# A change to a kernel

A Trainium2 kernel in raw Bass. Each change is traced through the code before it is run; then its result is given, and at the end why.

## The inputs

From the reference program:

~~~python
kernel_name = 'mk_xattn_ffn_d2_seqx_r4_8ab025'
~~~

The reference program's inputs, by name, type and shape:

~~~text
x: float32 [32, 112, 256]
ctx_1024: float32 [32, 375, 256]
L0_xattn_Wq: float32 [256, 1024]
L0_xattn_Wk: float32 [256, 1024]
L0_xattn_Wv: float32 [256, 1024]
L0_xattn_Wo: float32 [1024, 256]
L0_xattn_bo: float32 [256]
L0_ffn_w1: float32 [1024, 256]
L0_ffn_conv_w: float32 [1024, 1, 3]
L0_ffn_conv_b: float32 [1024]
L0_ffn_w2: float32 [256, 1024]
L1_xattn_Wq: float32 [256, 256]
L1_xattn_Wk: float32 [256, 256]
L1_xattn_Wv: float32 [256, 256]
L1_xattn_Wo: float32 [256, 256]
L1_xattn_q_norm_w: float32 [16]
L1_xattn_k_norm_w: float32 [16]
L1_ffn_w1: float32 [1024, 256]
L1_ffn_b1: float32 [1024]
L1_ffn_w2: float32 [256, 1024]
L1_ffn_b2: float32 [256]
~~~

## The kernel

This version passes the check below. Parts that the changes do not touch are left out, as marked.

~~~python
from contextlib import ExitStack
import numpy as np
import concourse.bass as bass
from concourse import mybir
F32 = mybir.dt.float32
F32R = mybir.dt.float32r
BF16 = mybir.dt.bfloat16
ALU = mybir.AluOpType
ACT = mybir.ActivationFunctionType
AX_X = mybir.AxisListType.X
P = 128
ROUND = 12582912.0
# ... lines 13 to 19 left out
class Steps:
# ... lines 21 to 30 left out
    def link(self, eng, ins):
        self.n += 1
        ins.then_inc(self.sem, 1)
        done = self.n if self.round is None else self.round * self.per + (self.base + self.n)
        eng.wait_ge(self.sem, done)
def xattn_ffn_kernel(nc, A, x3_dram, out):
    B, T, D = A["x"].shape
    S = A["ctx"].shape[2]
    INNER = A["wq0"].shape[1]
    F = A["f0w1T"].shape[1]
    H = 16
    DH0 = INNER // H
    DH1 = D // H
    DC = D // P
    IC = INNER // P
    FC = F // P
    KT = 3
    SK = S // KT
    SE = S + S % 2
    HT = 4
    SPLIT = 3
    assert SK * KT == S and SK <= P and IC == 8 and FC == 8 and DC == 2 and HT * T <= 512
# ... lines 53 to 56 left out
    assert B * D <= IC * SE + KT * INNER + 3 * KT * D and NCH * DC * CW <= 4 * DC * INNER
    G = H
    PAIRS = H // 2
    HEADS1 = [8 * c + n for c in range(DC) for n in (0, 4, 2, 6, 1, 5, 3, 7)]
    with ExitStack() as ctx:
        def sb(name, shape, dt=F32):
            return ctx.enter_context(nc.sbuf_tensor(name, shape, dt))
        def sem(name):
            return ctx.enter_context(nc.semaphore(name))
        ps = ctx.enter_context(nc.psum_tensor("ps", [P, 4, 512], F32))
        pt = ctx.enter_context(nc.psum_tensor("pt", [P, 2, 512], F32))
        pa = ctx.enter_context(nc.psum_tensor("pa", [P, 2, 512], F32))
        pt_b0, pt_b1 = (pt[:, n, :].bitcast(BF16) for n in range(2))
        pa_b0 = pa[:, 0, :].bitcast(BF16)
# ... lines 71 to 74 left out
        nhalf = sb("nhalf", [P, KT * H])
# ... lines 76 to 79 left out
        ropk = sb("ropk", [SK, KT, 2, DH1])
        nwq = sb("nwq", [T, 2, DH1])
        nwk = sb("nwk", [SK, 2, DH1])
# ... lines 83 to 120 left out
        k0_size, v0_size, k1_size = IC * SE, KT * INNER, KT * D
        room = sb("room", [P, k0_size + v0_size + 3 * k1_size])
        kT0 = room[:, 0:k0_size].rearrange("p (c s) -> p c s", c=IC)
        v0 = room[:, k0_size:k0_size + v0_size].rearrange("p (k n) -> p k n", k=KT)
        k1, k1a, k1b = (room[0:SK, k0_size + v0_size + n * k1_size:k0_size + v0_size + (n + 1) * k1_size]
                        .rearrange("p (k d) -> p k d", k=KT) for n in range(3))
# ... lines 127 to 139 left out
        probT = sb("probT", [SK, 8, KT, T])
# ... lines 141 to 146 left out
        oT = sb("oT", [P, IC, T], F32R)
        oT1 = sb("oT1", [P, DC, T])
# ... lines 149 to 169 left out
        krs = sb("krs", [SK, 3, KT * H])
# ... lines 171 to 174 left out
        v1 = sb("v1", [SK, KT, H // 2, 4, DH1])
# ... lines 176 to 184 left out
        outc = flat(probT)[0:T, 0:CH * D].rearrange("p (c d) -> p c d", c=CH)
# ... lines 186 to 188 left out
        hrel = [stage[n % 2][:, n // 2 * 2 * CW:(n // 2 + 1) * 2 * CW].rearrange("p (c n) -> p c n", c=2)
                for n in range(4)]
        hq3 = [flat(room, BF16)[:, n:n + HT * CW].rearrange("p (f n) -> p f n", f=HT)
               for room, n in ((q_room, 0), (q_room, HT * CW), (hp, 0), (hq3_room, 0))]
        hidden_a = [ps[:, 0:2, 0:CW], ps[:, 2:4, 0:CW], pt[:, 0:2, 0:CW]]
        hidden_b = hidden_a[0:2]
        mxh = flat(th)[:, 0:NCH * FC].rearrange("p (c f) -> p c f", f=FC)
        row2 = flat(th)[0:T, NCH * FC:NCH * FC + 2 * D].rearrange("p (n d) -> p n d", n=2)
        dg2 = flat(z)[:, 2 * B:2 * B + 2 * D].rearrange("p (n d) -> p n d", n=2)
        stage_half, hi_half, lo_half = ([v[:, :, n * INNER // 2:(n + 1) * INNER // 2] for n in range(2)]
                                        for v in (stage[0].rearrange("p (c n) -> p c n", c=DC), wk0[0], wk0[1]))
        names = (
# ... lines 201 to 207 stand in the diff
            "k1_sq k1_var k1_rope k1T_ready k1T_sb wo1_ready x3_ready x3_out dve_steps pool_steps "
            "dve_end wT_ready wT_sb rstd3 g_ready g_used x3_in x3_last scales3 xn3_ready xq3_ready xq3T_ready xq3T_sb hA_ready "
            "hA_max row_ready row_sb hB_ready hB_relu hB_q o3_ready o3_scaled x3b_ready o3_sum o3_low o3_high"
        ).split()
        s = {n: sem(n) for n in names}
        block = ctx.enter_context(nc.Block())
        AHEAD = 2
        ROWS = ((0, 64), (64, T))
        LEAD = 4
        def v0_bank(i):
            return (ps[0:SK, 1, :], ps[0:SK, 2, :], ps[0:SK, 3, :], ps[0:SK, 3, :], pt[0:SK, 1, :], pa[0:SK, 0, :])[i]
        OPENING, MIDDLE, CLOSING = range(3)
        def pair_of(i, part):
            if part == OPENING:
                return 0, i
            if part == CLOSING:
                return 1, i
            if i < LEAD:
                return 0, i
# ... lines 227 to 232 stand in the diff
        def _(sp):
            def load_w(dst, src, name):
                sp.dma_start(dst, src).then_inc(s[name], 16)
            def load_ctx(k):
                sp.dma_start(craw[:], A["ctx"][k].rearrange("(c p) s -> p c s", p=P)).then_inc(s["ctx_in"], 16)
            def load_x(k):
                sp.dma_start(xin[:], A["x"][k]).then_inc(s["x_in"], 16)
            wk0_half = [A["wk0"].rearrange("(c p) n -> p c n", p=P)[:, :, n * INNER // 2:(n + 1) * INNER // 2] for n in range(2)]
            load_w(stage_half[0], wk0_half[0], "wk0_in")
            load_ctx(0)
            load_w(stage_half[1], wk0_half[1], "wk0b_in")
            load_w(ident[:], A["ident"], "ident_ready")
# ... lines 245 to 263 left out
            def next_inputs(k):
# ... lines 265 to 267 left out
                sp.wait_ge(s["xbo_ready"], k)
# ... lines 269 to 281 left out
            def load_rows(first, end, name):
                sp.dma_start(x3_all[:, first:end, :], x3_rows[:, first:end, :]).then_inc(s[name], 16)
            sp.wait_ge(s["x3_out"], 16 * (B - 1) + 16)
            sp.wait_ge(s["pv"], at(0, CLOSING, B - 1))
# ... lines 286 to 300 left out
        def _(pe):
            TERMS = [(l, r, c) for l, r in ((1, 0), (0, 1), (0, 0)) for c in range(DC)]
            def exact3(dst, left, right, first=0, end=len(TERMS)):
                for n, (l, r, c) in list(enumerate(TERMS))[first:end]:
# ... lines 305 to 313 left out
            def k0_terms(j, first=0, end=len(TERMS)):
                return exact3(ps[:, (j + 1) % 4, 0:SE], lambda l, c: wk0[l][:, c, j * P:(j + 1) * P],
                              lambda r, c: cT[r][:, c, :], first, end)
            def v0_proj(k, pieces):
                for i in pieces:
                    if i < 3:
                        pe.wait_ge(s["k0_sb"], k * IC + (i + 5))
                    elif i == 3:
                        pe.wait_ge(s["v0_sb"], k * 6 + 3)
                    v0_terms(i).then_inc(s["v0_ready"], 1)
            def v0_terms(i, first=0, end=len(TERMS)):
                t, half = i // 2, i % 2
                return exact3(v0_bank(i), lambda l, c: cT[l][:, c, t * SK:(t + 1) * SK],
                              lambda r, c: wv0[r][:, c, half * 512:(half + 1) * 512], first, end)
# ... lines 328 to 333 left out
            def q0_proj(k, g, heads=range(HT)):
# ... lines 335 to 340 left out
                if HT - 1 in heads:
                    last.then_inc(s["q0_ready"], 1)
            def scores(i, part, b):
                layer, p = pair_of(i, part)
                if part != OPENING or i >= 2:
                    pe.wait_ge(s["exped"], at(i - 1, part, b))
                j = p - (IC - SPLIT)
                if layer == 0 and part == MIDDLE and j >= 0:
                    pe.wait_ge(s["k0_lo"], b * (SPLIT + 1) + (SPLIT + 1))
# ... lines 350 to 354 left out
                    last.then_inc(s["scores"], 1)
                    return
                if layer == 1 and p >= HT:
# ... lines 358 to 361 left out
                            last = pe.matmul(ps[0:T, 2 * (i % 2) + n, 0:SE], q[rows, h % 4, :], k1_split[rows, e, :],
                                             start=(e == 1), stop=(e == 0 and q is q1_hi))
                    last.then_inc(s["scores"], 1)
                    return
                for n in range(2):
                    if layer == 0:
                        r = DH0 * n
                        q, k = q0[r:r + DH0, p, :], kT0[r:r + DH0, p, 0:S]
                    else:
                        h = HEADS1[2 * p + n]
                        r = 64 * (h % 8 // 4)
                        q, k = q1[r:r + 64, h % 4, :], kT1[r:r + 64, 0, 0:S]
# ... lines 374 to 379 stand in the diff
                    pe.wait_ge(s["normed"], 2 * at(i, part, b) + 2)
                    pe.matmul(pt[:, 0, 511:512], identb[0:64, :], identb[0:64, 0:1], start=True, stop=True)
                    for n in range(2):
# ... lines 383 to 399 stand in the diff
                p = pair_of(i, part)[1]
                pe.wait_ge(s["pT_even"], at(i + 1, part, b))
                pe.wait_ge(s["pT_odd"], at(i + 1, part, b))
                for t in range(KT):
                    for n in range(2):
                        r = DH0 * n
                        h = 2 * p + n
                        last = pe.matmul(pa[r:r + DH0, p // HT, (p % HT) * T:(p % HT + 1) * T],
                                         v0[0:SK, t, h * DH0:(h + 1) * DH0], probT[:, 2 * (i % 4) + n, t, :],
                                         start=(t == 0), stop=(t == KT - 1))
                last.then_inc(s["pv"], 1)
            def values1(i, part, b):
                p = pair_of(i, part)[1]
                pe.wait_ge(s["pT_even"], at(i + 2, part, b))
                pe.wait_ge(s["pT_odd"], at(i + 2, part, b))
                for t in range(KT):
                    for n in range(4):
                        pair, odd = HEADS1[2 * p + n] // 2, HEADS1[2 * p + n] % 2
                        r = 32 * (pair % 4)
                        vals = v1[:, t, pair, 2 * odd:2 * odd + 2, :].rearrange("p a e -> p (a e)")
                        last = pe.matmul(pa[r:r + 32, 1, (pair // 4) * T:(pair // 4 + 1) * T], vals,
                                         probT[:, (2 * (i % 4) + n) % 8, t, :],
                                         start=(odd == 0 and t == 0), stop=(odd == 1 and t == KT - 1))
                last.then_inc(s["pv"], 2)
            def kv1_proj(b, t):
# ... lines 425 to 436 stand in the diff
                    if half == 1 and o is oT_lo:
                        pe.wait_ge(s["o_lo"], b * 2 + 2)
                    for j in range(HT * half, HT * half + HT):
                        last = pe.matmul(pa[0:T, 0, 0:D], o[:, j, :], w[:, j, :], start=(j == 0 and w is wo0_lo),
                                         stop=(j == IC - 1 and o is oT_lo))
                if half == 1:
                    last.then_inc(s["wo_ready"], 1)
            def query_turn(b, c):
                pe.wait_ge(s["q1_norm"], b * DC + (c + 1))
                pe.transpose(pa[:, 1, c * T:(c + 1) * T], q1b[:, c * P:(c + 1) * P], ident[0:T, 0:T])\
                    .then_inc(s["q1T_ready"], 1)
            def attention(part, b):
                count = G if part == MIDDLE else PAIRS
                for i in range(count):
                    if part == MIDDLE and pair_of(i + AHEAD, part) == (1, 0):
                        pe.wait_ge(s["q1_sb"], b + 1)
                    if part != OPENING and pair_of(i + AHEAD, part) == (1, HT):
                        pe.wait_ge(s["k1_lo"], b * 2 + 2)
                    if i + AHEAD < count:
                        scores(i + AHEAD, part, b)
                    if part == MIDDLE and i == 0:
                        pe.wait_ge(s["q1_rope"], b + 1)
                        pe.wait_ge(s["q1_sq"], b + 1)
                        v0_proj(b + 1, [5])
                        query_turn(b, 0)
                    if part == MIDDLE and i == 1:
                        pe.wait_ge(s["v0_sb"], b * 6 + 11)
                    if i >= 1:
                        turn(i - 1, part, b)
                    if part == MIDDLE and i == 3:
                        query_turn(b, 1)
# ... lines 468 to 474 stand in the diff
                        pe.wait_ge(s["v0_sb"], 6)
                    if i >= 3 and i % 2 == 1 and pair_of(i - 3, part)[0] == 0:
                        values0(i - 3, part, b)
                        values0(i - 2, part, b)
                    if i >= 3 and pair_of(i - 3, part) in ((1, 0), (1, 2), (1, 4), (1, 6)):
                        values1(i - 3, part, b)
                    if part != CLOSING and i >= count - 2:
                        k = 0 if part == OPENING else b + 1
                        if i == count - 2:
                            pe.wait_ge(s["exped"], at(count - 1, part, b))
                            if part == OPENING:
                                pe.wait_ge(s["w_lo"], 4)
                                pe.wait_ge(s["late_in"], 64)
                        kv1_proj(k, i - (count - 2))
                if part != CLOSING:
                    pe.wait_ge(s["exped"], at(count, part, b))
                    kv1_proj(k, 2)
                if part == MIDDLE:
                    wo1_product(b)
                turn(count - 1, part, b)
                if part == CLOSING:
                    values1(PAIRS - 2, part, b)
                    wo1_product(b)
                else:
                    values0(count - 2, part, b)
                    if part == OPENING:
                        pe.wait_ge(s["wo0_lo"], 1)
                    wo0_product(k, 0)
            def rest(b, last_batch):
                values0(G - 1, MIDDLE, b - 1)
                if not last_batch:
                    pe.wait_ge(s["kv1_sb"], b * KT + KT)
# ... lines 507 to 523 left out
                pe.matmul(pa[:, 1, 0:T], ones[0:T, :], diag[:], start=True, stop=True).then_inc(s["rb_ready"], 1)
# ... lines 525 to 527 left out
                for j in range(FC):
                    for c in range(DC):
                        last = pe.matmul(pt[:, j // HT, (j % HT) * T:(j % HT + 1) * T], f0w1[:, c, j * P:(j + 1) * P],
# ... lines 531 to 540 left out
                for j in range(FC):
                    if j % HT == 0:
                        pe.wait_ge(s["y_ready"], b * 2 + (j // HT + 1))
                    last = pe.transpose(pa[0:T, j // HT, (j % HT) * P:(j % HT + 1) * P], th[:, j, :], ident[:])
# ... lines 545 to 561 left out
                for c in range(DC):
                    for t in range(KT):
                        last = pe.transpose(pa[:, c, t * SK:(t + 1) * SK], k1b[:, t, c * P:(c + 1) * P],
                                            ident[0:SK, 0:SK])
                    last.then_inc(s["k1T_ready"], 1)
                for j in range(FC):
                    if j % HT == 0:
                        pe.wait_ge(s["hqT_sb"], b * 2 + (j // HT + 1))
                    last = pe.matmul(pt[0:T, 0, 0:D], hqT[:, j, :], f0w2[:, j, :], start=(j == 0), stop=(j == FC - 1))
                last.then_inc(s["ffn_ready"], 1)
                if not last_batch:
                    pe.wait_ge(s["q0_sb"], b * 2 + 3)
                    scores(0, MIDDLE, b)
# ... lines 575 to 578 left out
                for c in range(DC):
                    last = pe.transpose(pt[:, 0, c * T:(c + 1) * T], xn[:, c * P:(c + 1) * P], ident[0:T, 0:T])
# ... lines 581 to 585 left out
                for c in range(DC):
                    last = pe.matmul(pa[0:T, 0, 0:D], xn2T[:, c, :], wq1[:, c, :], start=(c == 0), stop=(c == DC - 1))
                last.then_inc(s["q1_ready"], 1)
                if not last_batch:
                    v0_terms(4, 0, 2)
                    pe.wait_ge(s["v0_sb"], b * 6 + 10)
                    pe.wait_ge(s["q0_sb"], b * 2 + 4)
                    scores(1, MIDDLE, b)
                    v0_terms(4, 2).then_inc(s["v0_ready"], 1)
                else:
# ... lines 596 to 601 left out
                    for i in range(AHEAD):
                        scores(i, CLOSING, b)
            def idle_products(count, bank):
                for _ in range(count):
                    pe.matmul(bank, wv0[0][:, 0, 0:P], cT[0][:, 0, :], start=True, stop=True)
            def weight_sum(n):
                pe.wait_ge(s["wsum_ready"], n + 1)
                pe.matmul(pa[:, 1, n:n + 1], ones[:], wmean[:, n:n + 1], start=True, stop=True)\
# ... lines 610 to 627 left out
            pe.wait_ge(s["q0_sb"], 2)
            pe.wait_ge(s["v0_sb"], 5)
            for i in range(AHEAD):
                scores(i, OPENING, 0)
            idle_products(12, pt[:, 0, 0:SE])
            attention(OPENING, 0)
            pe.wait_ge(s["w_quant"], 2)
            with pe.Fori(0, B - 1) as b:
                rest(b, False)
                attention(MIDDLE, b)
            rest(B - 1, True)
            attention(CLOSING, B - 1)
# ... lines 640 to 650 left out
            pe.transpose(pt[0:1, 0, 0:T], t8[0:T, 0, 0:1], ident[0:T, 0:T]).then_inc(s["g_ready"], 1)
            pe.wait_ge(s["g_used"], 2)
            pe.matmul(pt[:, 1, 0:1], ones[0:1, :], t8[0:1, 1, 0:1], start=True, stop=True).then_inc(s["g_ready"], 1)
# ... lines 654 to 680 left out
            idle_products(14, pa[:, 1, 0:SE])
            pe.wait_ge(s["g_used"], 3)
            pe.transpose(pt[0:1, 0, 0:P], t8[:, 2, 0:1], ident[:]).then_inc(s["g_ready"], 1)
            pe.wait_ge(s["g_used"], 4)
            pe.matmul(pt[:, 1, 0:1], ones[0:1, :], t8[0:1, 3, 0:1], start=True, stop=True).then_inc(s["g_ready"], 1)
# ... lines 686 to 690 left out
            def second(c, n):
# ... lines 692 to 695 left out
                dst = (pt if n < 2 else pa)[0:T, n % 2, 0:D]
# ... lines 697 to 705 left out
            for n in range(2):
                last = pe.matmul(pa[0:T, n, 0:D], ones[:, 0:T], dg2[:, n, :], start=True, stop=True)
            last.then_inc(s["row_ready"], 1)
            pe.wait_ge(s["row_sb"], 2)
            for c in range(NCH):
                for n in range(4):
                    if n < 3 and c + 1 < NCH:
                        hidden_again(c + 1, n + 1)
                    elif n == 3 and c + 2 < NCH:
# ... lines 715 to 717 left out
        def _(act):
            def copy(dst, src):
                return act.activation(dst, src, ACT.Copy)
            def ctx_hi(k):
                act.wait_ge(s["ctx_in"], k * 16 + 16)
                copy(cT[0][:, :, 0:S], craw[:]).then_inc(s["cT_hi"], 1)
            def k0_copy(k, pieces):
                for j in pieces:
                    act.wait_ge(s["k0_ready"], k * IC + (j + 1))
                    copy(kT0[:, j, :], ps[:, (j + 1) % 4, 0:SE]).then_inc(s["k0_sb"], 1)
            def x0_copy(k):
                act.wait_ge(s["xT0_ready"], k + 1)
                copy(xn0T[:], ps[:, 0, 0:DC * T].rearrange("p (c t) -> p c t", c=DC)).then_inc(s["xT0_sb"], 1)
            def v0_copy(k, pieces):
                for i in pieces:
                    act.wait_ge(s["v0_ready"], k * 6 + (i + 1))
                    copy(v0[0:SK, i // 2, (i % 2) * 512:(i % 2 + 1) * 512], v0_bank(i))\
                        .then_inc(s["v0_sb"], 1)
            def turned(i, part, b):
                if by_rows(i, part):
                    act.wait_ge(s["pT"], 2 * at(i, part, b) + 2)
                    copy(probT[:, 2 * (i % 4):2 * (i % 4) + 2, :, 0:64],
                         pt[0:SK, 0, 0:2 * KT * 64].rearrange("p (n k t) -> p n k t", n=2, k=KT))\
# ... lines 741 to 747 stand in the diff
                act.wait_ge(s["maxed"], at(i + 1, part, b))
                if part != OPENING or i >= 4:
                    act.wait_ge(s["pT"], 2 * at(i - 3, part, b))
                for n in range(2):
                    g = layer * H + 2 * p + n
                    ins = act.activation(prob(i, n), ps[0:T, 2 * (i % 2) + n, 0:S], ACT.Exp, bias=nmx[:, g:g + 1],
                                         accum_out=rsum[:, g:g + 1])
                ins.then_inc(s["exped"], 1)
            def weight_shift(n):
                act.wait_ge(s["w_clip"], n + 1)
                act.activation(flat((f0w1, f0w2)[n], BF16), stage[1 - n], ACT.Identity, bias=whole[:, 1:2])\
                    .then_inc(s["w_quant"], 1)
            def kv1_copy(b, t):
                act.wait_ge(s["kv1_ready"], b * KT + (t + 1))
                copy(k1[:, t, :], ps[0:SK, t, 0:D])
                act.activation(k1a[:, t, :], ps[0:SK, t, 0:D], ACT.Square)
                copy(v1[:, t, :, 0:4:3, :], ps[0:SK, t, D:2 * D].rearrange("p (j o e) -> p j o e", o=2, e=DH1))\
                    .then_inc(s["kv1_sb"], 1)
            def attention(part, b):
                count = G if part == MIDDLE else PAIRS
                k = 0 if part == OPENING else b + 1
                for i in range(count):
                    if part == OPENING and i in (1, 5):
                        weight_shift(i // 5)
                    if part == OPENING and i == 3:
                        weight_round(1)
                    if part == OPENING and i == 6:
                        act.wait_ge(s["wo0_in"], 16)
# ... lines 776 to 785 stand in the diff
                        exps(i + AHEAD, part, b)
                        if part == MIDDLE and i == 0:
                            v0_copy(b + 1, [5])
                        if part == MIDDLE and i == 3:
# ... lines 790 to 795 stand in the diff
                if part != CLOSING:
                    kv1_copy(k, 2)
                else:
                    o1_copy(part, b)
            def query_upper(b):
                act.wait_ge(s["q0_sb"], b * 2 + 4)
                copy(q0_hi[:], q0[:, IC - SPLIT:IC, :]).then_inc(s["k0_hi"], 1)
            def key_upper(b, j):
                act.wait_ge(s["k0_sb"], b * IC + 2 * IC)
                copy(k0_split[j][:, 0, :], kT0[:, IC - SPLIT + j, :]).then_inc(s["k0_hi"], 1)
            def key1_upper(b):
                act.wait_ge(s["k1T_sb"], b * DC + DC)
                copy(k1_split[:, 0, :], kT1[:, 1, :]).then_inc(s["k1_hi"], 1)
            def query_copies(b):
                act.wait_ge(s["q1T_ready"], b * DC + DC)
# ... lines 811 to 819 stand in the diff
                act.wait_ge(s["pv"], at(G, MIDDLE, b - 1))
                copy(oT[:, HT:IC, :], pa[:, 1, 0:HT * T].rearrange("p (j t) -> p j t", j=HT)).then_inc(s["o_sb"], 1)
                if not last_batch:
                    k0_copy(b + 1, range(0, 4))
                act.wait_ge(s["xqT_ready"], b + 1)
                copy(xqT[:], pt_b0[:, 0:DC * T].rearrange("p (c t) -> p c t", c=DC)).then_inc(s["xqT_sb"], 1)
                act.wait_ge(s["rb_ready"], b + 1)
                copy(rb[:], pa[:, 1, 0:T]).then_inc(s["rb_sb"], 1)
                if not last_batch:
                    k0_copy(b + 1, [4])
                for j in range(FC):
                    if j % HT == 0:
# ... lines 832 to 846 left out
                act.activation(hr[:, F // 2:F], pa[0:T, 1, :], ACT.Copy, scale=am[:, 4:5]).then_inc(s["hr_ready"], 1)
# ... lines 848 to 851 left out
                for n, bank in enumerate((pt_b0, pt_b1)):
                    act.wait_ge(s["hqT_ready"], b * 2 + (n + 1))
                    copy(hqT[:, HT * n:HT * n + HT, :], bank[:, 0:HT * T].rearrange("p (c t) -> p c t", c=HT))\
                        .then_inc(s["hqT_sb"], 1)
                for c in range(DC):
                    act.wait_ge(s["k1T_ready"], b * DC + (c + 1))
                    copy(kT1[:, c, 0:S], pa[:, c, 0:S]).then_inc(s["k1T_sb"], 1)
# ... lines 859 to 863 left out
                copy(xn2T[:], pt[:, 0, 0:DC * T].rearrange("p (c t) -> p c t", c=DC)).then_inc(s["xn2T_sb"], 1)
                if not last_batch:
                    exps(0, MIDDLE, b)
                act.wait_ge(s["q1_read"], b + 1)
                act.activation(qsq, pa[0:T, 0, 0:D], ACT.Square, scale=st[:, 2, 2:3]).then_inc(s["q1_sq"], 1)
                if not last_batch:
                    exps(1, MIDDLE, b)
                    v0_copy(b + 1, [4])
                else:
                    query_copies(b)
                    for i in range(AHEAD):
                        exps(i, CLOSING, b)
# ... lines 876 to 880 left out
            copy(hi_half[0], stage_half[0]).then_inc(s["w_hi"], 1)
# ... lines 882 to 884 left out
            copy(hi_half[1], stage_half[1]).then_inc(s["w_hi"], 1)
            act.wait_ge(s["wv0_in"], 16)
            copy(flat(wv0[0], F32R), stage[1]).then_inc(s["w_hi"], 1)
            k0_copy(0, range(4))
            act.wait_ge(s["wkv1_in"], 16)
            copy(flat(wkv1[0], F32R), stage[0][:, 0:DC * 2 * D]).then_inc(s["w_hi"], 1)
# ... lines 891 to 896 left out
            for i in range(AHEAD):
                exps(i, OPENING, 0)
            attention(OPENING, 0)
            with act.Fori(0, B - 1) as b:
                rest(b, False)
                attention(MIDDLE, b)
            rest(B - 1, True)
            attention(CLOSING, B - 1)
            for n, w in enumerate((f1w1, f1w2)):
                for c in range(DC):
                    act.wait_ge(s["wT_ready"], 2 * n + c + 1)
                    src = ps[:, 2 * n + c, :].bitcast(BF16)
                    if n == 0:
                        copy(w[:, c, :], src).then_inc(s["wT_sb"], 1)
                    else:
                        copy(w[:, :, c * P:(c + 1) * P], src.rearrange("p (f d) -> p f d", f=FC))\
# ... lines 913 to 919 left out
            def xqT3_copy(c):
                act.wait_ge(s["xq3T_ready"], c + 1)
                copy(xqT3[:, bass.ds(c, 1), :, :].rearrange("p a d n -> p (a d) n"),
# ... lines 923 to 948 left out
            copy(row2[:], pa[0:T, 0:2, 0:D]).then_inc(s["row_sb"], 1)
# ... lines 950 to 953 left out
        def _(dve):
# ... lines 955 to 957 left out
            def q0_copy(k, g):
                dve.wait_ge(s["q0_ready"], k * 2 + (g + 1))
                dve.tensor_scalar(q0[:, HT * g:HT * g + HT, :],
                                  ps[:, g + 1, 0:HT * T].rearrange("p (j t) -> p j t", j=HT),
                                  DH0 ** -0.5, None, ALU.mult).then_inc(s["q0_sb"], 1)
            def carry_wait():
                dve.tensor_copy(am[:, 7:8], nhalf[0:T, 0:1])
            def moments(src, n, k):
                link(dve.bn_stats(st[:, n, 2:8], src))
                carry_wait()
                dve.bn_aggr(st[:, n, 0:2], st[:, n, 2:8]).then_inc(s[f"var{n}"], 1)
            def normalise(dst, src, n, k):
                dve.wait_ge(s[f"rstd{n}"], k + 1)
                return dve.tensor_scalar(dst, src, st[:, n, 0:1], st[:, n, 2:3], ALU.subtract, ALU.mult)
            def centre(dst, src, n, k):
                dve.wait_ge(s[f"var{n}"], k + 1)
                link(dve.tensor_scalar(dst, src, st[:, n, 0:1], None, ALU.subtract))
            def turned(i, part, b):
# ... lines 976 to 986 stand in the diff
                g = layer * H + 2 * p
                dve.wait_ge(s["scores"], at(i + 1, part, b))
                top = dve.tensor_reduce(nmx[:, g:g + 2], ps[0:T, 2 * (i % 2):2 * (i % 2) + 2, 0:S], AX_X, ALU.max,
                                        negate=True)
                top.then_inc(s["maxed"], 1)
            def row_sum(i, part, b):
                layer, p = pair_of(i, part)
                g = layer * H + 2 * p
                dve.wait_ge(s["exped"], at(i + 1, part, b))
                dve.reciprocal(rinv[:, g:g + 2], rsum[:, g:g + 2]).then_inc(s["recip"], 1)
            def query_masks(b):
                dve.wait_ge(s["q1T_ready"], b * DC + 1)
                dve.tensor_tensor(q1[:], pa[:, 1, 0:T].unsqueeze(1).to_broadcast([P, 4, T]),
                                  mask1[:].unsqueeze(2).to_broadcast([P, 4, T]), ALU.mult).then_inc(s["q1_sb"], 1)
            def key1_rest(b):
                dve.wait_ge(s["k1T_sb"], b * DC + DC)
                dve.wait_ge(s["k1_hi"], b + 1)
                dve.tensor_tensor(k1_split[:, 1, :], kT1[:, 1, :], k1_split[:, 0, :].bitcast(F32), ALU.subtract)\
                    .then_inc(s["k1_lo"], 1)
            def query1_rest(b):
                dve.wait_ge(s["q1T_ready"], b * DC + DC)
                dve.wait_ge(s["q1_sb_act"], b + 1)
                for m in range(4):
                    ins = dve.scalar_tensor_tensor(q1_lo[:, m, :], pa[:, 1, T:2 * T], mask1[:, m:m + 1],
                                                   q1_hi[:, m, :].bitcast(F32), ALU.mult, ALU.subtract)
                ins.then_inc(s["k1_lo"], 1)
# ... lines 1013 to 1017 left out
            def query_scale(b, c):
                dve.wait_ge(s["q1_rope"], b + 1)
                dve.wait_ge(s["q1_rstd"], b * DC + (c + 1))
                half = q1b[:, c * P:(c + 1) * P].rearrange("p (h e) -> p h e", e=DH1)
                dve.tensor_tensor(half, half, qrs[:, 2, 8 * c:8 * c + 8].unsqueeze(2).to_broadcast([T, 8, DH1]),
                                  ALU.mult).then_inc(s["q1_norm"], 1)
            def query_rest(b):
                dve.wait_ge(s["k0_hi"], b * (SPLIT + 1) + (SPLIT + 1))
                dve.wait_ge(s["q0_sb"], b * 2 + 4)
                dve.tensor_tensor(q0_lo[:], q0[:, IC - SPLIT:IC, :], q0_hi[:].bitcast(F32), ALU.subtract)\
                    .then_inc(s["k0_lo"], 1)
            def key_rest(b, j):
                dve.wait_ge(s["k0_hi"], b * (SPLIT + 1) + (j + 1))
# ... lines 1031 to 1037 stand in the diff
            def k1_squares(b, t):
                dve.wait_ge(s["kv1_sb"], b * KT + (t + 1))
                dve.tensor_reduce(krs[:, 0, t * H:(t + 1) * H], k1a[:, t, :].rearrange("p (h e) -> p h e", e=DH1),
                                  AX_X, ALU.add).then_inc(s["k1_sq"], 1)
            def quantise(dst, src, tmp, b):
                link(dve.tensor_reduce(am[:, 0:1], src, AX_X, ALU.max, apply_absolute_value=True))
                dve.wait_ge(s["rstd1"], b + 1)
                link(dve.tensor_scalar(am[:, 0:1], am[:, 0:1], st[:, 1, 2:3], A8_EPS, ALU.mult, ALU.max))
                link(dve.reciprocal(am[:, 1:2], am[:, 0:1]))
                link(dve.tensor_scalar(am[:, 1:2], am[:, 1:2], st[:, 1, 2:3], 127.0, ALU.mult, ALU.mult))
                link(dve.tensor_scalar(tmp, src, am[:, 1:2], ROUND, ALU.mult, ALU.add))
                return dve.tensor_scalar(dst, tmp, ROUND, 127.0, ALU.subtract, ALU.min)
            def ternary(n, part):
# ... lines 1051 to 1055 left out
                elif part == 1:
                    dve.wait_ge(s["wsum_done"], n + 1)
                    link(dve.tensor_scalar(wmean[:, m:m + 1], pa[:, 1, n:n + 1], 1.0 / (F * D), 1e-5, ALU.mult,
# ... lines 1059 to 1063 left out
            def x3_step(n, b):
# ... lines 1065 to 1068 left out
                elif n == 1:
                    dve.wait_ge(s["x3_ready"], b + 2)
                    dve.tensor_reduce(mx3[:, bass.ds(b, 1)], x3[:], AX_X, ALU.max)
                elif n == 2:
                    link(dve.bn_stats(st[:, 3, 2:8], x3[:]))
                elif n == 3:
# ... lines 1075 to 1078 left out
            def scales(n, part):
# ... lines 1080 to 1087 left out
                elif part == 1:
# ... lines 1089 to 1092 left out
            def attention(part, b, last_middle=False):
                count = G if part == MIDDLE else PAIRS
                k = 0 if part == OPENING else b + 1
                for i in range(count):
                    if part == OPENING and i == count - 1:
# ... lines 1098 to 1100 left out
                    if part == OPENING and i in (1, 2, 4):
                        ternary(1, (1, 2, 4).index(i))
                    if i + AHEAD < count:
                        row_max(i + AHEAD, part, b)
                    if part == MIDDLE and i == 0:
                        query_scale(b, 0)
                    if i + 1 < count:
                        row_sum(i + 1, part, b)
                    if part == MIDDLE and i == 0:
                        query_masks(b)
                    if i >= 1:
                        turned(i - 1, part, b)
                    if part == MIDDLE and i == 1:
                        query_scale(b, 1)
                    if part == CLOSING and i == 0:
# ... lines 1116 to 1127 stand in the diff
                    k1_squares(k, 1)
                turned(count - 1, part, b)
                if last_middle:
                    scales(0, 1)
                if part != CLOSING:
                    k1_squares(k, 2)
                    dve.wait_ge(s["k1_sq"], k * KT + KT)
                    dve.tensor_scalar(krs[:, 1, :], krs[:, 0, :], 1.0 / DH1, RMS_EPS, ALU.mult, ALU.add)\
                        .then_inc(s["k1_var"], 1)
                if part == MIDDLE:
                    for n in range(5):
                        x3_step(n, b)
            def rest(b, last_batch):
                values_lo(b, 1)
# ... lines 1142 to 1148 left out
                dve.wait_ge(s["wo_ready"], b + 1)
                dve.wait_ge(s["xbo_ready"], b + 1)
                dve.tensor_tensor(x1[:], pa[0:T, 0, 0:D], xbo[:], ALU.add).then_inc(s["x1_ready"], 1)
                dve.wait_ge(s["x1_ready"], b + 1)
# ... lines 1153 to 1161 left out
                dve.wait_ge(s["hp_zero"], b + 1)
                for n in range(2):
                    dve.wait_ge(s["h_ready"], b * 2 + (n + 1))
                    dve.tensor_tensor(hp[:, HT * n:HT * n + HT, 1:T + 1],
                                      pt[:, n, 0:HT * T].rearrange("p (j t) -> p j t", j=HT),
# ... lines 1167 to 1179 left out
                for n in range(2):
                    dve.wait_ge(s["tanh_ready"], b * 2 + (n + 1))
                    half = slice(HT * n * T, (HT * n + HT) * T)
                    dve.scalar_tensor_tensor(flat(th)[:, half], flat(th)[:, half], 1.0, flat(z)[:, half], ALU.add,
                                             ALU.mult).then_inc(s["y_ready"], 1)
                for n, m in ((0, 3), (1, 6)):
                    dve.wait_ge(s["yT_ready"], b * 2 + (n + 1))
                    ins = dve.tensor_reduce(am[:, m:m + 1], pa[0:T, n, :], AX_X, ALU.max, apply_absolute_value=True)
# ... lines 1188 to 1195 left out
                link(dve.tensor_scalar(hr[:, lo], pa[0:T, 0, :], am[:, 4:5], ROUND, ALU.mult, ALU.add))
# ... lines 1197 to 1207 left out
                dve.scalar_tensor_tensor(x2[:], pt[0:T, 0, 0:D], am[:, 5:6], x1[:], ALU.mult, ALU.add)\
# ... lines 1209 to 1213 left out
                if not last_batch:
                    row_max(0, MIDDLE, b)
# ... lines 1216 to 1220 left out
                if not last_batch:
                    row_sum(0, MIDDLE, b)
                dve.wait_ge(s["q1_ready"], b + 1)
                dve.wait_ge(s["rstd2"], b + 1)
                dve.scalar_tensor_tensor(q1b[:].rearrange("p (h e) -> p h e", h=H),
                                         pa[0:T, 0, 0:D].rearrange("p (h e) -> p h e", h=H), st[:, 2, 2:3],
                                         ropq[:, 0:1, :].to_broadcast([T, H, DH1]), ALU.mult, ALU.mult)
                q = pa[0:T, 0, 0:D].rearrange("p (h o e) -> p h o e", h=H, o=2)
# ... lines 1229 to 1235 left out
                if not last_batch:
                    row_max(1, MIDDLE, b)
                else:
# ... lines 1239 to 1241 left out
                    for i in range(AHEAD):
                        row_max(i, CLOSING, b)
                    row_sum(0, CLOSING, b)
# ... lines 1245 to 1284 left out
            for i in range(AHEAD):
                row_max(i, OPENING, 0)
            row_sum(0, OPENING, 0)
            attention(OPENING, 0)
            with dve.Fori(0, B - 2) as b:
                step.begin(b)
                rest(b, False)
                attention(MIDDLE, b)
# ... lines 1293 to 1295 left out
            attention(MIDDLE, B - 2, True)
            rest(B - 1, True)
            attention(CLOSING, B - 1)
# ... lines 1299 to 1308 left out
            def spread(n):
                dve.wait_ge(s["g_ready"], 2 * n + 1)
                width = T if n == 0 else P
                dve.tensor_reduce(t8[0:1, 2 * n + 1, 0:1], pt[0:1, 0, 0:width], AX_X, ALU.max)\
# ... lines 1313 to 1336 left out
            link(dve.tensor_scalar(t8[:, 13, 0:1], pt[:, 1, 0:1], U8_EPS, 1.0 / 255.0, ALU.max, ALU.mult))
# ... lines 1338 to 1371 left out
            link(dve.tensor_scalar(t8[:, 14, 0:1], pt[:, 1, 0:1], U8_EPS, 1.0 / 255.0, ALU.max, ALU.mult))
# ... lines 1373 to 1384 left out
            def scale_out(c, n):
# ... lines 1386 to 1388 left out
                dve.tensor_tensor(scaled[:, 2 * n:2 * n + 2, :], (pt, pa)[n][0:T, :, 0:D],
# ... lines 1390 to 1408 left out
        def _(pool):
# ... lines 1410 to 1418 left out
            def add_bias(k):
                pool.wait_ge(s["x_in"], k * 16 + 16)
                pool.tensor_tensor(xbo[:], xin[:], bo[:], ALU.add).then_inc(s["xbo_ready"], 1)
            def attention(part, b, first, end):
                for i in range(first, end):
                    layer, p = pair_of(i, part)
                    pool.wait_ge(s["recip"], at(i + 1, part, b))
                    for n in range(2):
                        g = layer * H + 2 * p + n
                        pool.tensor_tensor(prob(i, n), prob(i, n), rinv[:, g:g + 1].to_broadcast([T, S]),
                                           ALU.mult).then_inc(s["normed"], 1)
                    if part == OPENING and i == 5 or part == MIDDLE and i == LEAD + PAIRS:
                        pool.memset(hp[:, :, 0:T + 2:T + 1], 0.0).then_inc(s["hp_zero"], 1)
            def rest(b, last_batch):
# ... lines 1433 to 1436 left out
                for t in range(KT):
                    if t == KT - 1 and not last_batch:
                        ctx_lo(b + 1)
                    pool.wait_ge(s["k1_sq"], b * KT + (t + 1))
                    pool.tensor_tensor(heads(k1b[:, t, :]), heads(k1[:, t, :]),
                                       ropk[:, t, 0:1, :].to_broadcast([SK, H, DH1]), ALU.mult)
                    for e, o in ((lo, hi), (hi, lo)):
                        ins = pool.tensor_tensor(heads(k1a[:, t, :], e), heads(k1[:, t, :], o),
                                                 ropk[:, t, 1:2, e].to_broadcast([SK, H, DH1 // 2]), ALU.mult)
# ... lines 1446 to 1451 left out
                step.link(pool, pool.tensor_tensor(krs[:, 2, :], krs[:, 1, :], nhalf[0:SK, :], ALU.pow))
                pool.wait_ge(s["y_ready"], b * 2 + 2)
                keys = k1b.rearrange("p k (h e) -> p (k h) e", e=DH1)
                pool.tensor_tensor(keys, keys, krs[:, 2, :].unsqueeze(2).to_broadcast([SK, KT * H, DH1]), ALU.mult)\
                    .then_inc(s["k1_rope"], 1)
                if not last_batch:
                    pool.wait_ge(s["x1_ready"], b + 1)
# ... lines 1459 to 1464 left out
                part = CLOSING if last_batch else MIDDLE
# ... lines 1466 to 1474 left out
                attention(part, b, 0 if last_batch else 1, PAIRS if last_batch else G)
# ... lines 1476 to 1481 left out
            attention(OPENING, 0, 0, PAIRS)
# ... lines 1483 to 1492 left out
            with pool.Fori(0, NCH) as c:
                for n in range(2):
                    half = slice(2 * n, 2 * n + 2)
                    pool.wait_ge(s["o3_sum"], c * 2 + (n + 1))
                    pool.tensor_tensor(x3n[:, half, :], x3_all[:, bass.ds(c * CH + 2 * n, 2), :],
# ... lines 1498 to 1501 left out
                    pool.tensor_tensor(outc[:, half, :], scaled[:, half, :], x3n[:, half, :], ALU.add)\
# ... lines 1503 to 1509 left out
def kernel(x, ctx_1024, L0_xattn_Wq, L0_xattn_Wk, L0_xattn_Wv, L0_xattn_Wo, L0_xattn_bo, L0_ffn_w1, L0_ffn_conv_w,
# ... lines 1511 to 1514 left out
    B, T, D = x.shape
    S = ctx_1024.shape[1]
    F = L0_ffn_w1.shape[0]
    H, KT = 16, 3
# ... lines 1519 to 1523 left out
        both = np.stack([w, np.concatenate([w[DH1 // 2:], w[:DH1 // 2]])])
# ... lines 1525 to 1528 left out
    ropk = _rope_table(1000.0, np.arange(S), DH1).reshape(KT, S // KT, 2, DH1).swapaxes(0, 1)
    arrays = {
# ... lines 1531 to 1537 left out
        "nwq": norm_rows(L1_xattn_q_norm_w, T), "nwk": norm_rows(L1_xattn_k_norm_w, S // KT),
# ... lines 1539 to 1554 left out
~~~

## The check

Each version is built for the chip and then run in the instruction-level simulator with its race detector on. The run must end, and the outputs must be finite and agree with the reference within bounds. A version can fail by a data race, a semaphore race, a deadlock, NaN or inf, wrong values, a read of memory that it has not written, or a refusal by the build. The simulator fills memory that was never written with NaN and refuses most reads of bytes that still belong to an earlier tile.

## Change 1, to the kernel above

~~~diff
--- before.py
+++ after.py
@@ -201,7 +201,7 @@
             "const_in wk0_in wk0b_in wv0_in wkv1_in f0w1_in f0w2_in late_in w_hi w_lo ident_ready zeros_ready "
             "wsum_ready wsum_done w_scale w_round w_clip w_quant wo0_in wo0_hi wo0_lo f1w1_in f1w2_in "
             "x_in ctx_in cT_hi cT_lo k0_ready k0_sb v0_ready v0_sb var0 rstd0 xn0_ready xT0_ready xT0_sb "
-            "q0_ready q0_sb k0_hi k0_lo k1_hi k1_lo hp_zero xbo_ready scores maxed exped recip normed pT pT_even pT_odd pv o_sb o_lo wo_ready x1_ready "
+            "q0_ready q0_sb k0_hi k0_lo k1_hi k1_lo hp_zero xbo_ready scores maxed exped recip normed pT pT_even pT_odd pv o_sb o1_sb o_lo wo_ready x1_ready "
             "var1 rstd1 xq_ready diag_ready xqT_ready rb_ready xqT_sb rb_sb kv1_ready kv1_sb h_ready h_sb conv0 "
             "conv_ready tanh_ready y_ready yT_ready am_ready hr_ready hq_ready hqT_ready hqT_sb ffn_ready x2_ready "
             "var2 rstd2 xn2_ready xn2T_ready xn2T_sb q1_ready q1_sq q1_var q1_rstd q1_read q1_rope q1_norm q1T_ready q1_sb q1_sb_act "
@@ -227,6 +227,14 @@
             return (1, i - LEAD) if i < LEAD + PAIRS else (0, i - PAIRS)
         def by_rows(i, part):
             return i % 2 == 1 and i + 1 + AHEAD < (G if part == MIDDLE else PAIRS)
+        def third_room(i, part):
+            first = LEAD + 2 if part == MIDDLE else 0
+            return part != OPENING and by_rows(i, part) and first < i < first + PAIRS - 2
+        pt_upper = pt[0:SK, 0, 0:2 * KT * 64]
+        def pt_lower(i, part):
+            return (pa[0:SK, 0, :] if third_room(i, part) else pt[0:SK, 1, :])[:, 0:2 * KT * (T - 64)]
+        def whole_bank(i, n, part):
+            return 1 - n if third_room(i - 1, part) else n
         def at(i, part, b):
             return i if part == OPENING else b * G + (PAIRS + i)
         @block.sync
@@ -374,6 +382,8 @@
                     last = pe.matmul(ps[0:T, 2 * (i % 2) + n, 0:S], q, k, start=True, stop=True)
                 last.then_inc(s["scores"], 1)
             def turn(i, part, b):
+                if part == MIDDLE and third_room(i, part):
+                    pe.wait_ge(s["o_lo"], b * 2 + 3)
                 if by_rows(i, part):
                     pe.wait_ge(s["pT_even"], at(i, part, b))
                     pe.wait_ge(s["pT_odd"], at(i, part, b))
@@ -383,17 +393,20 @@
                         for t in range(KT):
                             for bank, (r, e) in enumerate(ROWS):
                                 col = (n * KT + t) * (e - r)
-                                last = pe.transpose(pt[0:SK, bank, col:col + e - r],
+                                last = pe.transpose((pt_upper, pt_lower(i, part))[bank][:, col:col + e - r],
                                                     prob(i, n)[r:e, t * SK:(t + 1) * SK], ident[r:e, r:e])
                                 if n == 1 and t == KT - 1:
                                     last.then_inc(s["pT"], 1)
                     return
                 for n in range(2):
                     pe.wait_ge(s["normed"], 2 * at(i, part, b) + n + 1)
-                    if part != OPENING or i >= 1:
-                        pe.wait_ge(s["pT_odd" if n else "pT_even"], at(i, part, b))
+                    if third_room(i - 1, part):
+                        pe.wait_ge(s["pT_even"], at(i - 1 + n, part, b))
+                        pe.wait_ge(s["pT_odd"], at(i - 1, part, b))
+                    elif part != OPENING or i >= 1:
+                        pe.wait_ge(s["pT_odd" if n != whole_bank(i - 1, 0, part) else "pT_even"], at(i, part, b))
                     for t in range(KT):
-                        last = pe.transpose(pt[0:SK, n, t * T:(t + 1) * T],
+                        last = pe.transpose(pt[0:SK, whole_bank(i, n, part), t * T:(t + 1) * T],
                                             prob(i, n)[:, t * SK:(t + 1) * SK], ident[0:T, 0:T])
                     last.then_inc(s["pT"], 1)
             def values0(i, part, b):
@@ -425,12 +438,12 @@
                 exact3(ps[0:SK, t, :], lambda l, c: cT[l][:, c, t * SK:(t + 1) * SK],
                        lambda r, c: wkv1[r][:, c, :]).then_inc(s["kv1_ready"], 1)
             def wo1_product(b):
-                pe.wait_ge(s["o_sb"], b * 3 + 3)
+                pe.wait_ge(s["o1_sb"], b + 1)
                 for c in range(DC):
                     last = pe.matmul(ps[0:T, 3, 0:D], oT1[:, c, :], wo1[:, c, :], start=(c == 0), stop=(c == DC - 1))
                 last.then_inc(s["wo1_ready"], 1)
             def wo0_product(b, half):
-                pe.wait_ge(s["o_sb"], b * 3 + (half + 1))
+                pe.wait_ge(s["o_sb"], b * 2 + (half + 1))
                 if half == 0:
                     pe.wait_ge(s["o_lo"], b * 2 + 1)
                 for o, w in ((oT, wo0_lo), (oT, wo0_hi), (oT_lo, wo0_hi)):
@@ -468,7 +481,7 @@
                     if part == MIDDLE and i == 3:
                         pe.wait_ge(s["v0_sb"], b * 6 + 12)
                     if part == MIDDLE and pair_of(i - 3, part) == (0, HT):
-                        pe.wait_ge(s["o_sb"], b * 3 + 3)
+                        pe.wait_ge(s["o1_sb"], b + 1)
                     if part == OPENING and i == 2:
                         weight_sum(1)
                     if part == OPENING and i == 3:
@@ -741,7 +754,7 @@
                         .then_inc(s["pT_even"], 1)
                 else:
                     act.wait_ge(s["pT"], 2 * at(i, part, b) + 1)
-                    copy(probT[:, 2 * (i % 4), :, :], pt[0:SK, 0, 0:KT * T].rearrange("p (k t) -> p k t", k=KT))\
+                    copy(probT[:, 2 * (i % 4), :, :], pt[0:SK, whole_bank(i, 0, part), 0:KT * T].rearrange("p (k t) -> p k t", k=KT))\
                         .then_inc(s["pT_even"], 1)
             def exps(i, part, b):
                 layer, p = pair_of(i, part)
@@ -776,10 +789,8 @@
                         copy(wo0_hi[:], stage[1].rearrange("p (c n) -> p c n", c=IC)).then_inc(s["wo0_hi"], 1)
                     if part == MIDDLE and i == LEAD + PAIRS + 2:
                         o1_copy(part, b)
-                    if part != CLOSING and i == count - 2:
-                        act.wait_ge(s["pv"], at(count - HT, part, b))
-                        copy(oT[:, 0:HT, :], pa[:, 0, 0:HT * T].rearrange("p (j t) -> p j t", j=HT))\
-                            .then_inc(s["o_sb"], 1)
+                    if part == OPENING and i == count - 2:
+                        o0_copy(at(HT, part, b))
                     if i >= 1:
                         turned(i - 1, part, b)
                     if i + AHEAD < count:
@@ -790,6 +801,8 @@
                             query_copies(b)
                         if part == MIDDLE and i == 4:
                             query_upper(b)
+                        if part == MIDDLE and i == 5:
+                            o0_copy(at(HT, part, b))
                     elif part != CLOSING:
                         kv1_copy(k, i - (count - 2))
                 turned(count - 1, part, b)
@@ -811,9 +824,12 @@
                 for m in range(4):
                     ins = act.activation(q1_hi[:, m, :], pa[:, 1, T:2 * T], ACT.Copy, scale=mask1[:, m:m + 1])
                 ins.then_inc(s["q1_sb_act"], 1)
+            def o0_copy(done):
+                act.wait_ge(s["pv"], done)
+                copy(oT[:, 0:HT, :], pa[:, 0, 0:HT * T].rearrange("p (j t) -> p j t", j=HT)).then_inc(s["o_sb"], 1)
             def o1_copy(part, b):
                 act.wait_ge(s["pv"], at(PAIRS + (LEAD if part == MIDDLE else 0), part, b))
-                copy(oT1[:], pa[:, 1, 0:DC * T].rearrange("p (j t) -> p j t", j=DC)).then_inc(s["o_sb"], 1)
+                copy(oT1[:], pa[:, 1, 0:DC * T].rearrange("p (j t) -> p j t", j=DC)).then_inc(s["o1_sb"], 1)
             def rest(b, last_batch):
                 if not last_batch:
                     ctx_hi(b + 1)
@@ -976,11 +992,11 @@
                 dve.wait_ge(s["pT"], 2 * at(i, part, b) + 2)
                 if by_rows(i, part):
                     dve.tensor_copy(probT[:, 2 * (i % 4):2 * (i % 4) + 2, :, 64:T],
-                                    pt[0:SK, 1, 0:2 * KT * (T - 64)].rearrange("p (n k t) -> p n k t", n=2, k=KT))\
+                                    pt_lower(i, part).rearrange("p (n k t) -> p n k t", n=2, k=KT))\
                         .then_inc(s["pT_odd"], 1)
                 else:
                     dve.tensor_copy(probT[:, 2 * (i % 4) + 1, :, :],
-                                    pt[0:SK, 1, 0:KT * T].rearrange("p (k t) -> p k t", k=KT))\
+                                    pt[0:SK, whole_bank(i, 1, part), 0:KT * T].rearrange("p (k t) -> p k t", k=KT))\
                         .then_inc(s["pT_odd"], 1)
             def row_max(i, part, b):
                 layer, p = pair_of(i, part)
@@ -1031,7 +1047,7 @@
                 dve.tensor_tensor(k0_split[j][:, 1, :], kT0[:, IC - SPLIT + j, :], k0_split[j][:, 0, :].bitcast(F32),
                                   ALU.subtract).then_inc(s["k0_lo"], 1)
             def values_lo(b, half):
-                dve.wait_ge(s["o_sb"], b * 3 + (half + 1))
+                dve.wait_ge(s["o_sb"], b * 2 + (half + 1))
                 part = slice(HT * half, HT * half + HT)
                 dve.tensor_tensor(oT_lo[:, part, :], pa[:, half, 0:HT * T].rearrange("p (j t) -> p j t", j=HT),
                                   oT[:, part, :].bitcast(F32), ALU.subtract).then_inc(s["o_lo"], 1)
@@ -1116,12 +1132,15 @@
                         key1_rest(b)
                     if part == MIDDLE and i == 4 or part == CLOSING and i == 0:
                         query1_rest(b)
-                    if part == MIDDLE and i == 5:
+                    if part == MIDDLE and i == 10:
                         query_rest(b)
+                    if part == MIDDLE and i == 6:
+                        values_lo(k, 0)
                 if part == OPENING:
                     dve.wait_ge(s["w_quant"], 2)
                 if part != CLOSING:
-                    values_lo(k, 0)
+                    if part == OPENING:
+                        values_lo(k, 0)
                     k1_squares(k, 0)
                     if last_middle:
                         scales(0, 0)
~~~

### Trace

1. The diff, in order.
   - Names: adds semaphore `o1_sb`.
   - Helpers: `third_room`, `pt_upper`, `pt_lower` (lower rows to pa bank 0 or pt bank 1) and `whole_bank` (swaps pt banks 0 and 1).
   - PE `turn`: new `o_lo` wait, new destinations and new `pT_even`/`pT_odd` waits.
   - PE `wo1_product`, `wo0_product` and the (0, HT) wait: `o_sb` at three per batch becomes `o_sb` at two plus `o1_sb` at one.
   - ACT `turned`: bank of n=0. ACT `attention`: the oT half-0 copy goes from i=14 to i=5 in MIDDLE and stays at i=6 in OPENING. `o0_copy` is new, and `o1_copy` increments `o1_sb`.
   - DVE `turned`: sources. `values_lo`: threshold, and its place moves to i=6 in MIDDLE. `query_rest`: i=5 to i=10.

2. Index sets. H=16 gives G=16, PAIRS=8, LEAD=4. MIDDLE pairs: i=0..3 are layer 0 p=0..3, i=4..11 are layer 1, i=12..15 are layer 0 p=4..7. `by_rows` holds for odd i up to 11 in MIDDLE, and for 1 and 3 otherwise. `first < i < first + PAIRS - 2` is 6<i<12 in MIDDLE, so third rooms are 7, 9, 11. In CLOSING it is 0<i<6, so 1 and 3. OPENING has none. At i=0, `third_room(-1)` has a true `by_rows(-1)` in Python, but -1 is not above 6 or 0, so it is false.

3. Do the `o_sb` counts agree? OPENING `o0_copy` gives 1. `rest(0)` copies the upper half and gives 2. MIDDLE 0 gives 3, `rest(1)` gives 4. `values_lo(0,0)` waits 1, `values_lo(0,1)` waits 2, `values_lo(1,0)` waits 1*2+1=3. `wo0_product(k,half)` waits the same values. `o1_sb` rises once in each MIDDLE (i=14) and once in CLOSING, so `b + 1` is right, with B at the end. All increments of each come from ACT in order.

4. Does `o0_copy(at(HT, part, b))` at ACT i=5 see pairs 0..3 whole? `pv` is 8 after the opening's eight pairs, the last from `values0(G - 1, MIDDLE, b - 1)`. PE adds 2 at i=3 and 2 at i=5, giving 12 = at(4, MIDDLE, 0). In a middle trip b=1 that is 28 = 16+12. The products go to `pa[..., p // HT, ...]`, bank 0 for p<4. Later `values1` and `values0(12..15)` write bank 1, so bank 0 holds complete sums. The copy is covered.

5. Is the old content of oT or oT_lo still wanted at i=5 or 6? Its last reader is `wo0_product(b,1)` in `rest(b)`, before the `pv` increments on PE. The Trainium skill states that matmuls start and complete in program order, so `pv` covers it for ACT, and `o_sb` carries it to DVE. The allocation of `oT_lo` is in lines left out, so an alias with a buffer live in the middle cannot be settled. `oT` has its own printed `sb`.

6. Can the new wait `pe.wait_ge(s["o_lo"], b * 2 + 3)` be met? Before MIDDLE b, `o_lo` is 1 from the opening and 2 from `values_lo(0,1)`. `values_lo(1,0)` gives 3. For b=1: 3, then 4 in `rest(1)`, then 5 = 1*2+3. PE first asks at `turn(7)`, trip i=8. DVE reaches `values_lo` in trip 6 after `row_max(8)` (scores(8), PE trip 6), `row_sum(7)` (exps(7), ACT trip 5) and `turned(5)` (turn(5), PE trip 6). ACT `o0_copy` needs only PE trip 5. None needs PE trip 8, so no cycle arises.

7. Does pa bank 0 have another user around turns 7, 9, 11? `v0_proj(b + 1, [5])` writes it at i=0 and `v0_copy` reads it before the `v0_sb` wait b*6+12 at PE i=3. Then values0 0..3, ACT's copy and DVE's `values_lo` follow, and `o_lo` orders them before `turn(7)`. `turn(9)` waits `pT_odd` at(9), so DVE has read turn 7's part. The next writer is `wo0_product(k,0)`, after `values0(14)`, which waits `pT_odd` at(15) and so covers `turned(11)`. Bank conflicts close on these waits, and ACT and DVE reads of the bank are ordered by `o_sb`.

8. CLOSING has no `o_lo` wait. Is bank 0 free at `turn(1)`? It held the q1 product. DVE reads it for `q1b` and ACT for `qsq`. Closing layer 1 scores need q1 through `query_turn`, which waits `q1_norm`. `query_scale` waits `q1_rope` and `q1_rstd`. The DVE read comes before the q1b result. The chain from `q1_sq` to `q1_rstd` is partly in left-out lines, but the rstd values can only come from those squares. Closing products are `values1` in bank 1 and `wo1_product` in ps bank 3, so nothing collides.

9. Bank swap, `turn(8)`. n=0 goes to pt bank 1, last used by turn 6's n=1 and read by DVE. It waits `pT_even` at(7) and `pT_odd` at(7), so `turned(6)` is done. n=1 goes to pt bank 0, which holds turn 7's upper rows, read by ACT. It waits `pT_even` at(8). Good. `turn(9)` waits both at(9) before writing bank 0 and pa 0.
   `turn(10)`: bank 1 was read by ACT for turn 8, and `pT_even` at(9) covers it. Bank 0 waits `pT_even` at(10). Good.

10. Leaving the swap: `turn(12)` is swapped, since `third_room(11)` holds. `turn(13)` is whole and unswapped. `whole_bank(12,0)` is 1, so n=0 waits `pT_odd` at(13): bank 0 was turn 12's n=1, a DVE read. n=1 waits `pT_even` at(13): bank 1 was ACT's. `turn(14)` returns to even then odd. CLOSING turns 4 and 5 behave alike. `turn(2)` in MIDDLE follows a non-third row turn: upper to ACT and lower to DVE, the plain rule.

11. Do the readers use the same banks? ACT n=0 reads `whole_bank(i, 0, part)` at pT 2*at+1, DVE n=1 reads `whole_bank(i, 1, part)` at 2*at+2. At i=8 these are banks 1 and 0, as written. By rows, ACT reads columns 0..383 of pt bank 0 and DVE reads `pt_lower`, 2*KT*(T-64) columns on both sides. pT still rises by two per turn, so the `exps` wait 2*at(i-3) stands.

12. Row tiles: the Trainium skill warns that different row tiles must not write one bank at once. Upper rows go to pt 0 and lower rows to pa 0, separate banks. The neighbouring `values1` writes pa bank 1. `turn(8)` n=1 on bank 0 waits for ACT's read first. No overlap is found.

13. probT reuse: `values1(4)` at PE i=7 precedes `turn(8)` at i=8, and `values0(2..3)` at i=5 precedes `turn(6)`. The pT increments follow those reads in PE order, so writing slots 0 and 1 (turn 8) and slots 4 and 5 (turn 6) again is safe.

14. `query_rest` at DVE i=10. q0_hi is written at ACT i=4. First use is `scores(13)` at PE i=11, p=5, waiting `k0_lo` b*4+4. DVE trip 10 needs scores(12) and turn(9), both in PE trip 10, so it is reachable. q0 and q0_hi are next overwritten in the following batch. All `k0_lo` increments come from DVE.

15. OPENING: `values_lo(k, 0)` stays at the end, after `o_sb` 1. `o0_copy(at(4))` waits pv 4, the old count-HT=4. The new `wo0_lo` path is unaltered.

16. Weighing: every count, bank and order traced closes. The riskiest access is the lower-row transpose into pa bank 0 at `turn(7)`, closed by `pe.wait_ge(s["o_lo"], b * 2 + 3)`. The remaining doubts are the unseen aliasing of `oT_lo` and the unprinted lines near the closing. The forecast is that the version passes.

Verdict before the run: it passes the check (chance of passing: 90 in 100).

### Result

The version passed the check. It also gave the right result on a Trainium2 chip.

## Why change 1 passed

A near version failed with a data race:

~~~text
PsumBankConflict: PSUM bank conflict (core 0): PE WRITE(pt) and the earlier DVE READ(pt) both use PSUM bank 4, partitions 0-31, and nothing orders them: the earlier instruction is DVE instruction #184 and engine PE is only synchronized with DVE instructions through #181.
Prior Instruction I-3837 : DVE TensorCopy wait:S[pT]>=R[DVE_tmp_3834] out=[dt.float32@probT_set+336:[[2688, 125], [1, 336]]] in=[dt.float32@pt_set:[[1024, 125], [1, 336]]]  update:S[pT_odd]++1
[cut]
~~~

From that version to this one:

~~~diff
--- before.py
+++ after.py
@@ -405,5 +405,5 @@
                         pe.wait_ge(s["pT_odd"], at(i - 1, part, b))
                     elif part != OPENING or i >= 1:
-                        pe.wait_ge(s["pT_odd" if n else "pT_even"], at(i, part, b))
+                        pe.wait_ge(s["pT_odd" if n != whole_bank(i - 1, 0, part) else "pT_even"], at(i, part, b))
                     for t in range(KT):
                         last = pe.transpose(pt[0:SK, whole_bank(i, n, part), t * T:(t + 1) * T],
~~~

The swap is easiest to break where it ends. In MIDDLE, `third_room(11, part)` holds, so turn 12 puts n=0 in pt bank 1 and n=1 in pt bank 0. `third_room(12, part)` is false, so turn 13 puts n=0 back in bank 0, which the Vector engine's copy of turn 12 read. The passing line picks its semaphore by the previous layout: `"pT_odd" if n != whole_bank(i - 1, 0, part) else "pT_even"`. With `whole_bank(12, 0, part)` equal to 1, n=0 waits `pT_odd` and n=1 waits `pT_even`, both at(13), which needs `turned(12)`.

The near version chose by n alone, so n=0 waited for ACT's `pT_even` and left the DVE read unordered. The message fits. The read starts at offset 0 of pt, and its 336 columns go to `probT_set+336`, slot 1, so i%4 is 0. The register wait points to the loop, hence likely turn 12 read and turn 13 write, a pair the message does not name. After turn 8, turn 9 waits on both semaphores.

The deciding rule comes from the message: nothing may leave a PE write and a DVE read of one bank unordered. The Trainium skill agrees that such pairs must be guarded by semaphore per bank and quadrant.

The trace in hindsight. The forecast was right. Step 10 decided it: `turn(13)` n=0 waits `pT_odd` at(13) because bank 0 was last a DVE read, the very pair the near version left open.

Step 13 is false where it says "precedes `turn(8)` at i=8": PE calls `turn(i - 1, part, b)`, so turn 8 runs in trip 9. `values1(4)` in trip 7 still precedes it. Step 15 calls the `wo0_lo` path new, but that wait already stands in the kernel before the change; the step is right that it is unaltered.

Step 8 rested on left-out lines for the chain from `q1_sq` to `q1_rstd` and for the last batch's setup; step 5 left the allocation of `oT_lo` open; step 14's account of the next q0 overwrite also leaned on unprinted lines. The pass shows no fault from these in the simulator, and the chip run gave the right result.

To carry over. When a change swaps which PSUM bank each engine reads, check the first step after the swap ends: each write must be ordered after the engine that last read that bank, not only after the one that will read it next.
